# FFN pipeline rebalanced: low-half split on GpSimd, rotary angles on VectorE, down-projection one slot later, gate-weight selector matmul widened to 128 rows

A Trainium2 kernel in raw Bass, reviewed for correctness before it was run.

## The reference

~~~python
import numpy as np
import jax
import jax.numpy as jnp
def _softmax(x, axis=-1):
    return jax.nn.softmax(x, axis=axis)
def _gelu(x):
    return jax.nn.gelu(x, approximate=True)
def _silu(x):
    return jax.nn.silu(x)
def _sigmoid(x):
    return jax.nn.sigmoid(x)
def _layernorm(x, axis=-1, eps=1e-05):
    m = jnp.mean(x, axis=axis, keepdims=True)
    v = jnp.var(x, axis=axis, keepdims=True)
    return (x - m) / jnp.sqrt(v + eps)
def _scatter_add(tgt, idx, src, axis=0):
    return tgt.at[idx].add(src)
def _segment_sum(src, seg, n):
    return jax.ops.segment_sum(src, seg, n)
kernel_name = 'mk_macaron_d1_jaxref_r8_3621d6'
def setup_inputs(seed: int=0):
    np.random.seed(seed)
    _w = jnp.asarray
    def _L0_attn_setup():
        import jax, jax.numpy as jnp
        import numpy as np
        B, N, DE, H, DH = (2, 128, 128, 16, 64)
        DK = H * DH
        MIN_EXP = -30.0
        EPS = 0.0001
        key = jax.random.key(seed)
        ks = jax.random.split(key, 8)
        def g(i, shape, sc=1.0):
            return jax.random.normal(ks[i], shape, jnp.float32) * sc
        freqs = 10000.0 ** (-np.arange(DH // 2, dtype=np.float64) / (DH // 2))
        omega = jnp.asarray(np.tile(freqs[None, :], (H, 1)), jnp.float32)
        return {'x': g(0, (B, N, DE)), 'Wq': g(1, (DE, 2 * DK), 1.0 / np.sqrt(DE)), 'Wk': g(2, (DE, 2 * DK), 1.0 / np.sqrt(DE)), 'Wv': g(3, (DE, 2 * DK), 1.0 / np.sqrt(DE)), 'Wo': g(4, (2 * DK, DE), 1.0 / np.sqrt(2 * DK)), 'omega': omega, 'mu_raw': g(5, (H,)) - 2.0, 'sigma_raw': g(6, (H,)), 'eta_raw': jnp.ones((H,), jnp.float32), 'gamma_raw': jnp.ones((H,), jnp.float32), 'tau': jnp.ones((H,), jnp.float32), 'nu_raw': jnp.ones((H,), jnp.float32) * 4.0}
    _L0_attn_in = _L0_attn_setup()
    def _L0_ffn_setup():
        import jax, jax.numpy as jnp
        import numpy as np
        B, S, D = (4, 256, 128)
        E, K = (8, 2)
        H = 176
        key = jax.random.key(seed)
        kx, kr, k1, k2, k3 = jax.random.split(key, 5)
        s = 0.02
        return {'x': jax.random.normal(kx, (B, S, D), dtype=jnp.float32), 'w_router': jax.random.normal(kr, (E, D), dtype=jnp.float32) * s, 'w1': jax.random.normal(k1, (E, D, H), dtype=jnp.float32) * s, 'w2': jax.random.normal(k2, (E, H, D), dtype=jnp.float32) * s, 'w3': jax.random.normal(k3, (E, D, H), dtype=jnp.float32) * s}
    _L0_ffn_in = _L0_ffn_setup()
    _d = {'L0_attn_x': _L0_attn_in['x'], 'L0_attn_Wq': _L0_attn_in['Wq'], 'L0_attn_Wk': _L0_attn_in['Wk'], 'L0_attn_Wv': _L0_attn_in['Wv'], 'L0_attn_Wo': _L0_attn_in['Wo'], 'L0_attn_omega': _L0_attn_in['omega'], 'L0_attn_mu_raw': _L0_attn_in['mu_raw'], 'L0_attn_sigma_raw': _L0_attn_in['sigma_raw'], 'L0_attn_eta_raw': _L0_attn_in['eta_raw'], 'L0_attn_gamma_raw': _L0_attn_in['gamma_raw'], 'L0_attn_tau': _L0_attn_in['tau'], 'L0_attn_nu_raw': _L0_attn_in['nu_raw'], 'L0_ffn_w_router': _L0_ffn_in['w_router'], 'L0_ffn_w1': _L0_ffn_in['w1'], 'L0_ffn_w2': _L0_ffn_in['w2'], 'L0_ffn_w3': _L0_ffn_in['w3']}
    _x0 = _d['L0_attn_x']
    _d['L0_attn_x'] = jax.random.normal(jax.random.fold_in(jax.random.key(seed), 1), (8, 512, 128), dtype=_x0.dtype)
    del _x0
    return _d
def reference(L0_attn_x, L0_attn_Wq, L0_attn_Wk, L0_attn_Wv, L0_attn_Wo, L0_attn_omega, L0_attn_mu_raw, L0_attn_sigma_raw, L0_attn_eta_raw, L0_attn_gamma_raw, L0_attn_tau, L0_attn_nu_raw, L0_ffn_w_router, L0_ffn_w1, L0_ffn_w2, L0_ffn_w3):
    def _L0_attn_ref(x, Wq, Wk, Wv, Wo, omega, mu_raw, sigma_raw, eta_raw, gamma_raw, tau, nu_raw):
        import jax, jax.numpy as jnp
        import numpy as np
        B, N, DE, H, DH = (2, 128, 128, 16, 64)
        DK = H * DH
        MIN_EXP = -30.0
        EPS = 0.0001
        B_, N_, _ = x.shape
        H_, d_half = omega.shape
        DH_ = 2 * d_half
        DKt = H_ * DH_
        def cproj(W):
            z = x @ W
            D = W.shape[1] // 2
            zc = jax.lax.complex(z[..., :D], z[..., D:])
            return zc.reshape(B_, N_, H_, DH_)
        q, k, v = (cproj(Wq), cproj(Wk), cproj(Wv))
        om = jnp.concatenate([omega, -omega], axis=-1)
        t = jnp.arange(N_, dtype=jnp.float32)
        ang = t[:, None, None] * om[None]
        phase = jax.lax.complex(jnp.cos(ang), jnp.sin(ang))
        qr = q * phase[None]
        kr = k * phase[None]
        mu = jax.nn.sigmoid(mu_raw) + EPS
        dt = jnp.abs(t[:, None] - t[None, :])
        E = jnp.exp(jnp.clip(-mu[:, None, None] * dt[None], MIN_EXP, 0.0))
        s = jnp.einsum('bihd,bjhd->bhij', qr, jnp.conj(kr)).real
        qn = (q.real ** 2 + q.imag ** 2).sum(-1).transpose(0, 2, 1)
        kn = (k.real ** 2 + k.imag ** 2).sum(-1).transpose(0, 2, 1)
        sigma_sq = jax.nn.softplus(sigma_raw)
        eta_sq = jax.nn.softplus(eta_raw)
        gamma_sq = jax.nn.softplus(gamma_raw)
        V = (sigma_sq / (2.0 * mu))[:, None, None] * (1.0 - E * E) + (eta_sq + gamma_sq)[:, None, None]
        maha = jnp.maximum(qn[..., None] + (E * E)[None] * kn[:, :, None, :] - 2.0 * E[None] * s, 0.0) / V[None]
        nu = jax.nn.softplus(nu_raw)
        coef = (-0.5 * tau * (nu + DH_))[None, :, None, None]
        logits = coef * jnp.log1p(maha / nu[None, :, None, None]) - 0.5 * DH_ * jnp.log(V)[None]
        causal = t[:, None] >= t[None, :]
        logits = jnp.where(causal[None, None], logits, -jnp.inf)
        A = jax.nn.softmax(logits, axis=-1)
        out = jnp.einsum('bhij,bjhd->bihd', A.astype(v.dtype), v)
        y = jnp.concatenate([out.real.reshape(B_, N_, DKt), out.imag.reshape(B_, N_, DKt)], axis=-1)
        return y @ Wo
    def _L0_ffn_ref(x, w_router, w1, w2, w3):
        import jax, jax.numpy as jnp
        import numpy as np
        B, S, D = (4, 256, 128)
        E, K = (8, 2)
        H = 176
        bsz, seqlen, dim = x.shape
        xf = x.reshape(-1, dim)
        scores = jax.nn.softmax(xf @ w_router.T, axis=-1)
        expert_weights, expert_indices = jax.lax.top_k(scores, K)
        h = jax.nn.silu(jnp.einsum('td,edh->eth', xf, w1)) * jnp.einsum('td,edh->eth', xf, w3)
        y = jnp.einsum('eth,ehd->etd', h, w2)
        y_t = jnp.swapaxes(y, 0, 1)
        sel = jnp.take_along_axis(y_t, expert_indices[:, :, None], axis=1)
        out = jnp.sum(expert_weights[:, :, None] * sel, axis=1)
        return out.reshape(bsz, seqlen, dim)
    x = L0_attn_x
    x = x + 0.5 * _L0_ffn_ref(_layernorm(x, axis=-1), L0_ffn_w_router, L0_ffn_w1, L0_ffn_w2, L0_ffn_w3)
    x = x + _L0_attn_ref(_layernorm(x, axis=-1), L0_attn_Wq, L0_attn_Wk, L0_attn_Wv, L0_attn_Wo, L0_attn_omega, L0_attn_mu_raw, L0_attn_sigma_raw, L0_attn_eta_raw, L0_attn_gamma_raw, L0_attn_tau, L0_attn_nu_raw)
    x = x + 0.5 * _L0_ffn_ref(_layernorm(x, axis=-1), L0_ffn_w_router, L0_ffn_w1, L0_ffn_w2, L0_ffn_w3)
    return x
_drawn_inputs = setup_inputs
def setup_inputs(seed=0):
    import zlib
    import numpy as np
    out = dict(_drawn_inputs(seed))
    spreads = {'L0_attn_eta_raw': (1.0, 0.6),
     'L0_attn_gamma_raw': (1.0, 0.6),
     'L0_attn_tau': (1.0, 0.2),
     'L0_attn_nu_raw': (4.0, 0.6)}
    factors = {'L0_ffn_w_router': 8.0, 'L0_ffn_w1': 8.0, 'L0_ffn_w2': 8.0, 'L0_ffn_w3': 8.0}
    for name, (base, spread) in spreads.items():
        noise = np.random.default_rng([zlib.crc32(name.encode()), seed]).standard_normal(out[name].shape)
        drawn = base * np.exp(spread * noise) if base else spread * noise
        out[name] = jnp.asarray(drawn.astype(out[name].dtype))
    for name, factor in factors.items():
        out[name] = (out[name] * factor).astype(out[name].dtype)
    return out
~~~

## The kernel before

This version passed the check below.

Parts that the change does not touch are left out, as marked.

~~~python
from contextlib import ExitStack
import numpy as np
import concourse.bass as bass
from concourse import mybir
F32 = mybir.dt.float32
F32R = mybir.dt.float32r
ALU = mybir.AluOpType
ACT = mybir.ActivationFunctionType
AX = mybir.AxisListType
P = 128
D = 128
B, N = 8, 512
TILES = N // P
TT = B * TILES
H, DH = 16, 64
NE, FH = 8, 176
HC = NE * FH // P
LN_EPS = 1e-5
MU_EPS = 1e-4
MIN_EXP = -30.0
MASKED = -1e18
COEF_MIN = 1e-20
HIGHEST = 3.0e38
OFF = {0: 0, 2: 128, 3: 512, 1: 1024}
ORDER = (0, 2, 3, 1)
SW = 1280
(NEG_MU, NEG_A, A_PLUS_B, LAM_SCALE, NEG_LN_NU, INV_COEF, COEF, NEG_NU_A, NEG_COEF, U_MIN) = range(10)
NPAR = 10
TWO_PI_HI, TWO_PI_MID = 6.28125, 0.0019350051879882812
TWO_PI_LO = float(2 * np.pi - TWO_PI_HI - TWO_PI_MID)
ROUND_MAGIC = 12582912.0
PI_BELOW = 3.1415925
def wait(eng, sem, value):
    if not (isinstance(value, int) and value <= 0):
        eng.wait_ge(sem, value)
def apart(eng, passed):
    eng.sem_inc(passed, 1)
def mm3(pe, out, lhs, rhs, start, stop):
    pe.matmul(out, lhs[1], rhs[0], start=start, stop=False)
    pe.matmul(out, lhs[0], rhs[1], start=False, stop=False)
# ... lines 41 to 60 left out
def setup_phase(nc, s):
    with ExitStack() as ctx:
        sb = lambda name, shape, dt=F32: ctx.enter_context(nc.sbuf_tensor(name, shape, dt))
        sem = lambda name: ctx.enter_context(nc.semaphore(name))
# ... lines 65 to 80 left out
        GROUP = N // P
# ... lines 82 to 122 left out
        def _(a):
# ... lines 124 to 131 left out
            for g in range(H // GROUP):
                cols = slice(g * N, (g + 1) * N)
                a.wait_ge(wv_t, g + 1)
                a.activation(wvT[:, cols], turn_bank[g % 2], ACT.Copy).then_inc(wv_sb, 1)
                a.wait_ge(wp_mm, g + 1)
                a.activation(s.wp[0][:, cols], prod_bank[g % 2], ACT.Copy).then_inc(wp_hi, 1)
            a.wait_ge(ffn_in, 64)
            a.activation(s.w2s[0][:], w2_raw[:], ACT.Copy).then_inc(hi_done, 1)
            for k in range(2):
                a.activation(s.w13[0][:, k * HC * P:(k + 1) * HC * P], w13_raw[:, k], ACT.Copy).then_inc(hi_done, 1)
            a.activation(s.wr[0][:], wr_raw[:], ACT.Copy).then_inc(hi_done, 1)
        @block.vector
        def _(v):
            count = [0]
            def step(ins):
                count[0] += 1
                ins.then_inc(dve, 1)
                v.wait_ge(dve, count[0])
            v.memset(s.ones[:], 1.0)
            v.wait_ge(small_in, 32)
# ... lines 152 to 205 left out
            for g in range(H // GROUP):
                cols = slice(g * N, (g + 1) * N)
                v.wait_ge(wp_hi, g + 1)
                v.tensor_tensor(s.wp[1][:, cols], prod_bank[g % 2], s.wp[0][:, cols].bitcast(F32),
                                ALU.subtract).then_inc(wp_lo, 1)
            for k in range(2):
                cols = slice(k * HC * P, (k + 1) * HC * P)
                v.wait_ge(hi_done, k + 2)
                v.tensor_tensor(s.w13[1][:, cols], w13_raw[:, k], s.w13[0][:, cols].bitcast(F32),
                                ALU.subtract).then_inc(lo_done, 1)
            v.wait_ge(hi_done, 4)
            v.tensor_tensor(s.wr[1][:], wr_raw[:], s.wr[0][:].bitcast(F32), ALU.subtract).then_inc(lo_done, 1)
        @block.gpsimd
        def _(g):
            g.wait_ge(hi_done, 1)
            g.tensor_tensor(s.w2s[1][:], w2_raw[:], s.w2s[0][:].bitcast(F32), ALU.subtract).then_inc(lo_done, 1)
def norm_phase(nc, s, tag, route):
    with ExitStack() as ctx:
        sb = lambda name, shape, dt=F32: ctx.enter_context(nc.sbuf_tensor(f"{name}_{tag}", shape, dt))
        sem = lambda name: ctx.enter_context(nc.semaphore(f"{name}_{tag}"))
# ... lines 226 to 230 left out
        DEEP = 4
        xn = sb("xn", [P, DEEP, TILES, P])
        dve, root_done = sem("dve_chain"), sem("root_done")
        shift_done, xn_act = sem("shift_done"), sem("xn_act")
        BY_DVE = TILES // 2
        var_done, xn_done, xt_done, xhi_done, xlo_done = (sem(n) for n in (
            "var_done", "xn_done", "xt_done", "xhi_done", "xlo_done"))
        score_in, exp_done, w_done, wt_done = (sem(n) for n in ("score_in", "exp_done", "w_done", "wt_done"))
        wt_copied = (sem("wt_copied_act"), sem("wt_copied_dve"))
        if route:
            e_s = sb("e_s", [P, TT, NE])
            sm = sb("sm", [P, 3, TT])
            logitT = sb("logitT", [NE, 2, N])
            pick = sb("pick", [P, 2, TT, NE])
            rest = sb("rest", [P, TT, NE])
            hi_r = sb("hi_r", [P, TT, NE], F32R)
            w16 = sb("w16", [P, TT, 2 * NE])
            sel_raw = sb("sel_raw", [2 * NE, HC * P])
            sel_in, sel_done = sem("sel_in"), sem("sel_done")
            product_done, product_sb, turned = sem("product_done"), sem("product_sb"), sem("turned")
        banks = (s.pS[:, 0:N], s.pS[:, N:2 * N], s.pQK[:, 0:N], s.pQK[:, N:2 * N])
        product_bank = (s.p5[0:NE, :], s.p6[0:NE, :])
        weight_bank = (s.pS[0:2 * NE, 0:N], s.pS[0:2 * NE, N:2 * N], s.p5[0:2 * NE, :], s.p6[0:2 * NE, :])
        logits = s.p7[:, 0:TT * NE].rearrange("p (t e) -> p t e", e=NE)
        flat = lambda t: t.rearrange("p a b -> p (a b)")
        block = ctx.enter_context(nc.Block())
        if route:
            @block.sync
            def _(sp):
                sp.dma_start(sel_raw[:], s.sel).then_inc(sel_in, 16)
        @block.tensor
        def _(pe):
            def turn(i, k):
                pe.wait_ge(xn_done, i * DEEP + k + 1)
                pe.wait_ge(xn_act, i * DEEP + k + 1)
                wait(pe, xlo_done, i * DEEP)
                for q in range(TILES):
                    last = pe.transpose(banks[k][:, q * P:(q + 1) * P], xn[:, k, q], s.ident[:])
                last.then_inc(xt_done, 1)
            def product(c):
                toks = slice(c * N, (c + 1) * N)
                pe.wait_ge(xlo_done, c + 1)
                wait(pe, product_sb, c - 1)
                mm3(pe, product_bank[c % 2], (s.wr[0][:], s.wr[1][:]), (s.xT[0][:, toks], s.xT[1][:, toks]),
                    True, True).then_inc(product_done, 1)
            def turn_product(c):
                pe.wait_ge(product_sb, c + 1)
                for k in range(TILES):
                    last = pe.transpose(logits[:, c * TILES + k], logitT[:, c % 2, k * P:(k + 1) * P],
                                        s.ident[0:NE, 0:NE])
                last.then_inc(turned, 1)
            if not route:
                with nc.tensor.Fori(0, B // DEEP) as i:
                    for k in range(DEEP):
                        turn(i, k)
            else:
                for c in range(B + DEEP):
                    if c < B:
# ... lines 289 to 294 left out
                for c in range(B):
                    if c >= 4:
                        pe.wait_ge(wt_copied[c % 2], c // 2 - 1)
                    for k in range(TILES):
                        last = pe.transpose(weight_bank[c % 4][:, k * P:(k + 1) * P],
                                            w16[:, c * TILES + k, :], s.ident[:])
                    last.then_inc(wt_done, 1)
        @block.scalar
        def _(a):
            a.wait_ge(var_done, 1)
            a.activation(root[:], var[:], ACT.Sqrt).then_inc(root_done, 1)
            nc.scalar.preload_act_table_set("natural_log_exp_and_others")
            def normalise(i, k):
                for q in range(BY_DVE, TILES):
                    t = (i * DEEP + k) * TILES + q
                    last = a.activation(xn[:, k, q], s.x_sb[:, bass.ds(t, 1), :].rearrange("p a d -> p (a d)"),
                                        ACT.Identity, bias=shift[:, bass.ds(t, 1)], scale=rstd[:, bass.ds(t, 1)])
                last.then_inc(xn_act, 1)
            def high(i, k):
                a.wait_ge(xt_done, i * DEEP + k + 1)
                a.activation(s.xT[0][:, bass.ds((i * DEEP + k) * N, N)], banks[k], ACT.Copy).then_inc(xhi_done, 1)
            a.wait_ge(shift_done, 1)
            if not route:
                with nc.scalar.Fori(0, B // DEEP) as i:
                    a.wait_ge(xt_done, i * DEEP)
                    for k in range(DEEP):
# ... lines 321 to 323 left out
            else:
                a.wait_ge(sel_in, 16)
                a.activation(s.selr[:], sel_raw[:], ACT.Copy).then_inc(sel_done, 1)
                for c in range(B + DEEP - 1):
                    if c < B and c % DEEP == 0:
                        wait(a, xt_done, c)
                        for k in range(DEEP):
                            normalise(c // DEEP, k)
                    if c < B:
                        high(c // DEEP, c % DEEP)
                    if c >= DEEP - 1:
                        q = c - DEEP + 1
                        a.wait_ge(product_done, q + 1)
                        wait(a, turned, q - 1)
                        a.activation(logitT[:, q % 2], product_bank[q % 2], ACT.Copy).then_inc(product_sb, 1)
                a.wait_ge(score_in, 1)
                a.activation(e_s[:], e_s[:], ACT.Exp).then_inc(exp_done, 1)
                for c in range(0, B, 2):
                    a.wait_ge(wt_done, c + 1)
                    a.activation(s.wT[:, c * N:(c + 1) * N], weight_bank[c % 4], ACT.Copy).then_inc(wt_copied[0], 1)
        @block.vector
        def _(v):
            count = [0]
            def step(ins):
                count[0] += 1
                ins.then_inc(dve, 1)
                v.wait_ge(dve, count[0])
            v.tensor_scalar(var[:], s.mv[:, :, 1], LN_EPS, None, ALU.add).then_inc(var_done, 1)
            v.wait_ge(root_done, 1)
            step(v.reciprocal(rstd[:], root[:]))
            step(v.tensor_tensor(tmp[:], rstd[:], rstd[:], ALU.mult))
            step(v.tensor_tensor(tmp[:], tmp[:], var[:], ALU.mult))
            step(v.tensor_scalar(tmp[:], tmp[:], -0.5, 1.5, ALU.mult, ALU.add))
            step(v.tensor_tensor(rstd[:], rstd[:], tmp[:], ALU.mult))
            v.scalar_tensor_tensor(shift[:], s.mv[:, :, 0], -1.0, rstd[:], ALU.mult, ALU.mult).then_inc(shift_done, 1)
            def normalise(i, k):
                for q in range(BY_DVE):
                    t = (i * DEEP + k) * TILES + q
                    last = v.tensor_scalar(xn[:, k, q], s.x_sb[:, bass.ds(t, 1), :].rearrange("p a d -> p (a d)"),
                                           s.mv[:, bass.ds(t, 1), 0], rstd[:, bass.ds(t, 1)],
                                           ALU.subtract, ALU.mult)
                last.then_inc(xn_done, 1)
            def low(i, k):
                v.wait_ge(xhi_done, i * DEEP + k + 1)
                cols = bass.ds((i * DEEP + k) * N, N)
                v.tensor_tensor(s.xT[1][:, cols], banks[k], s.xT[0][:, cols].bitcast(F32),
                                ALU.subtract).then_inc(xlo_done, 1)
            with nc.vector.Fori(0, B // DEEP) as i:
                v.wait_ge(xt_done, i * DEEP)
                for k in range(DEEP):
                    normalise(i, k)
                for k in range(DEEP):
                    low(i, k)
            if route:
                v.wait_ge(turned, B)
                wide = lambda t: t.unsqueeze(2).broadcast_to([P, TT, NE])
                step(v.tensor_reduce(sm[:, 0], logits, AX.X, ALU.max))
                v.tensor_tensor(e_s[:], logits, wide(sm[:, 0]), ALU.subtract).then_inc(score_in, 1)
                v.wait_ge(exp_done, 1)
                step(v.tensor_reduce(sm[:, 1], e_s[:], AX.X, ALU.add))
                step(v.reciprocal(sm[:, 2], sm[:, 1]))
                step(v.tensor_tensor(e_s[:], e_s[:], wide(sm[:, 2]), ALU.mult))
                prio = s.prio[:].unsqueeze(1).broadcast_to([P, TT, NE])
                for k, src in enumerate((e_s, rest)):
                    step(v.tensor_reduce(sm[:, 0], src[:], AX.X, ALU.max))
                    step(v.tensor_tensor(pick[:, k], src[:], wide(sm[:, 0]), ALU.is_equal))
                    step(v.tensor_tensor(pick[:, k], pick[:, k], prio, ALU.mult))
                    step(v.tensor_reduce(sm[:, 1], pick[:, k], AX.X, ALU.max))
                    step(v.tensor_tensor(pick[:, k], pick[:, k], wide(sm[:, 1]), ALU.is_equal))
                    if k == 0:
                        step(v.scalar_tensor_tensor(flat(rest[:]), flat(pick[:, 0]), -2.0, flat(e_s[:]),
                                                    ALU.mult, ALU.add))
                step(v.tensor_tensor(pick[:, 0], pick[:, 0], pick[:, 1], ALU.add))
                step(v.tensor_tensor(e_s[:], e_s[:], pick[:, 0], ALU.mult))
                step(v.tensor_copy(hi_r[:], e_s[:]))
                step(v.tensor_copy(w16[:, :, 0:NE], hi_r[:].bitcast(F32)))
                v.tensor_tensor(w16[:, :, NE:2 * NE], e_s[:], hi_r[:].bitcast(F32),
                                ALU.subtract).then_inc(w_done, 1)
                for c in range(1, B, 2):
                    v.wait_ge(wt_done, c + 1)
                    v.tensor_copy(s.wT[:, c * N:(c + 1) * N], weight_bank[c % 4]).then_inc(wt_copied[1], 1)
def ffn_phase(nc, s, tag, last_phase, rotary):
    with ExitStack() as ctx:
        sb = lambda name, shape, dt=F32: ctx.enter_context(nc.sbuf_tensor(f"{name}_{tag}", shape, dt))
        sem = lambda name: ctx.enter_context(nc.semaphore(f"{name}_{tag}"))
        silu = sb("silu", [P, 2, N])
        gated = sb("gated", [P, 2, N])
        hid = sb("hid", [P, 2, N])
        hid_hi = sb("hid_hi", [P, 2, N], F32R)
        hid_lo = sb("hid_lo", [P, 2, N], F32R)
        yT = sb("yT", [P, N])
        stats = sb("stats", [P, TILES, 6])
        mean_var = sb("mean_var", [P, TILES, 2])
        aggr_done, pe_passed, dve_passed = sem("aggr_done"), sem("pe_passed"), sem("dve_passed")
        guw_done, silu_done, gated_done, hid_done, hi_done, lo_done = (sem(n) for n in (
            "guw_done", "silu_done", "gated_done", "hid_done", "hi_done", "lo_done"))
        y_slot, y_out, y_turned, x_done, stat_done, stored = (sem(n) for n in (
            "y_slot", "y_out", "y_turned", "x_done", "stat_done", "stored"))
        g_bank = (s.pS[:, 0:N], s.pQK[:, 0:N])
        u_bank = (s.pS[:, N:2 * N], s.pQK[:, N:2 * N])
        w_bank = (s.pS[:, 2 * N:3 * N], s.p5[:])
        y_bank = (s.p6[:], s.p7[:])
        SLOTS = 2 * HC
        COPY, TURN, ADD, STATS, AGGR, KEEP, AHEAD = range(7)
        if rotary:
            omega = sb("omega", [P, 4])
            t_row = sb("t_row", [P, N])
            ang = sb("ang", [P, 4, N])
            turns = sb("turns", [P, 2, 4, N])
            reduced = sb("reduced", [P, 2, 4, N])
            pool, angle_in, angles, trig_done, trig_neg, trig_out = (sem(n) for n in (
                "pool_chain", "angle_in", "angles", "trig_done", "trig_neg", "trig_out"))
        block = ctx.enter_context(nc.Block())
        def slots(eng, body):
            for u in range(AHEAD):
                body(0, u, False, False)
            with eng.Fori(0, B // 2 - 1) as i:
                for u in range(AHEAD, SLOTS + AHEAD):
                    body(i, u, False, u >= HC)
            for u in range(AHEAD, SLOTS):
                body(B // 2 - 1, u, True, u >= HC)
        @block.tensor
        def _(pe):
            def products(i, u):
                e, k, c, par = i * SLOTS + u, u % HC, i * 2 + u // HC, u % 2
                hid_cols = slice(k * P, (k + 1) * P)
                up_cols = slice((HC + k) * P, (HC + k + 1) * P)
                toks = bass.ds(c * N, N)
                xT = (s.xT[0][:, toks], s.xT[1][:, toks])
                wait(pe, silu_done, e - 1)
                mm3(pe, g_bank[par], tuple(w[:, hid_cols] for w in s.w13), xT, True, True)
                wait(pe, gated_done, e - 1)
                mm3(pe, u_bank[par], tuple(w[:, up_cols] for w in s.w13), xT, True, True)
                wait(pe, hid_done, e - 1)
                apart(pe, pe_passed)
                pe.matmul(w_bank[par], s.selr[:, hid_cols], s.wT[:, toks],
                          start=True, stop=True).then_inc(guw_done, 1)
            products(0, 0)
            products(0, 1)
            def turn(c, par):
                pe.wait_ge(y_out, c + 1)
                for k in range(TILES):
                    last = pe.transpose(y_bank[par][:, k * P:(k + 1) * P], yT[:, k * P:(k + 1) * P], s.ident[:])
                last.then_inc(y_turned, 1)
            def body(i, u, end, before):
                e, k, c, par = i * SLOTS + u, u % HC, i * 2 + u // HC, u % 2
                if not (end and u + 2 >= SLOTS):
                    products(i, u + 2)
                pe.wait_ge(lo_done, e + 1)
                if k == 0:
                    wait(pe, x_done, c - 1)
                mm3(pe, y_bank[(u // HC) % 2], tuple(w[:, k * P:(k + 1) * P] for w in s.w2s),
                    (hid_hi[:, par], hid_lo[:, par]), k == 0, k == HC - 1).then_inc(y_slot, 1)
                if before and k == TURN:
                    turn(c - 1, (u // HC - 1) % 2)
            slots(nc.tensor, body)
            turn(B - 1, 1)
        @block.scalar
        def _(a):
            def do_silu(i, u):
                e, par = i * SLOTS + u, u % 2
                a.wait_ge(guw_done, e + 1)
                wait(a, gated_done, e - 1)
                a.activation(silu[:, par], g_bank[par], ACT.Silu).then_inc(silu_done, 1)
            def copy_out(c, par):
                a.wait_ge(y_slot, (c + 1) * HC)
                wait(a, y_turned, c)
                a.activation(yT[:], y_bank[par], ACT.Copy, scale=0.5).then_inc(y_out, 1)
            def body(i, u, end, before):
                e, k, c, par = i * SLOTS + u, u % HC, i * 2 + u // HC, u % 2
                if not (end and u + 1 == SLOTS):
                    do_silu(i, u + 1)
                a.wait_ge(hid_done, e + 1)
                wait(a, y_slot, e - 1)
                a.activation(hid_hi[:, par], hid[:, par], ACT.Copy).then_inc(hi_done, 1)
                if before and k == COPY:
                    copy_out(c - 1, (u // HC - 1) % 2)
                if rotary and end and u == AHEAD:
                    a.wait_ge(angles, 1)
                    a.activation(reduced[:, 1], reduced[:, 1], ACT.Sin).then_inc(trig_done, 1)
                    a.activation(turns[:, 0], reduced[:, 0], ACT.Sin).then_inc(trig_done, 1)
            do_silu(0, 0)
            slots(nc.scalar, body)
            copy_out(B - 1, 1)
        @block.vector
        def _(v):
            def gate(i, u):
                e, par = i * SLOTS + u, u % 2
                v.wait_ge(silu_done, e + 1)
                v.tensor_tensor(gated[:, par], u_bank[par], silu[:, par], ALU.mult).then_inc(gated_done, 1)
            def body(i, u, end, before):
                e, k, c, par = i * SLOTS + u, u % HC, i * 2 + u // HC, u % 2
                v.wait_ge(gated_done, e + 1)
                v.tensor_tensor(hid[:, par], w_bank[par], gated[:, par], ALU.mult).then_inc(hid_done, 1)
                if not (end and u + 1 == SLOTS):
                    gate(i, u + 1)
                v.wait_ge(hi_done, e + 1)
                wait(v, y_slot, e - 1)
                v.tensor_tensor(hid_lo[:, par], hid[:, par], hid_hi[:, par].bitcast(F32),
                                ALU.subtract).then_inc(lo_done, 1)
                if before and ADD <= k <= KEEP:
                    finish(c - 1, (u // HC - 1) % 2, k)
            def finish(c, par, part):
                if part == ADD:
                    v.wait_ge(y_turned, c + 1)
                    xc = s.x_sb[:, bass.ds(c * TILES, TILES), :]
                    v.tensor_tensor(xc, y_bank[par].rearrange("p (a b) -> p a b", a=TILES), xc,
                                    ALU.add).then_inc(x_done, 1)
                elif last_phase:
                    return
                elif part == STATS:
                    v.wait_ge(x_done, c + 1)
                    apart(v, dve_passed)
                    for k in range(TILES):
                        last = v.bn_stats(stats[:, k, :],
                                          s.x_sb[:, bass.ds(c * TILES + k, 1), :].rearrange("p a d -> p (a d)"))
                    last.then_inc(stat_done, 1)
                elif part == AGGR:
                    v.wait_ge(stat_done, c + 1)
                    apart(v, dve_passed)
                    for k in range(TILES):
                        last = v.bn_aggr(mean_var[:, k, :], stats[:, k, :])
                    last.then_inc(aggr_done, 1)
                elif part == KEEP:
                    v.wait_ge(aggr_done, c + 1)
                    v.tensor_copy(s.mv[:, bass.ds(c * TILES, TILES), :], mean_var[:])
            gate(0, 0)
            slots(nc.vector, body)
            for part in (ADD, STATS, AGGR, KEEP):
                finish(B - 1, 1, part)
        if rotary:
            @block.gpsimd
            def _(g):
                count = [0]
                def step(ins):
                    count[0] += 1
                    ins.then_inc(pool, 1)
                    g.wait_ge(pool, count[0])
                g.wait_ge(angle_in, 32)
                for k in range(4):
                    last = g.tensor_scalar(ang[:, k], t_row[:], omega[:, k:k + 1], None, ALU.mult)
                step(last)
                for k, quarter in enumerate((0.0, 0.25)):
                    step(g.tensor_scalar(turns[:, k], ang[:], float(1 / (2 * np.pi)), quarter, ALU.mult, ALU.add))
                    step(g.tensor_scalar(turns[:, k], turns[:, k], ROUND_MAGIC, ROUND_MAGIC, ALU.add, ALU.subtract))
                    src = ang[:]
                    whole = reduced[:, 1] if k == 0 else turns[:, 0]
                    for part in (TWO_PI_HI, TWO_PI_MID, TWO_PI_LO):
                        step(g.tensor_scalar(whole, turns[:, k], -part, None, ALU.mult))
                        step(g.tensor_tensor(reduced[:, k], src, whole, ALU.add))
                        src = reduced[:, k]
                    step(g.tensor_scalar(reduced[:, k], reduced[:, k], float(np.pi / 2) * k, PI_BELOW,
                                         ALU.add, ALU.min))
                    last = g.tensor_scalar(reduced[:, k], reduced[:, k], -PI_BELOW, None, ALU.max)
                    if k == 0:
                        step(last)
                last.then_inc(angles, 1)
                g.wait_ge(trig_done, 2)
                g.tensor_scalar(turns[:, 1], turns[:, 0], -1.0, None, ALU.mult).then_inc(trig_neg, 1)
            @block.sync
            def _(sp):
                sp.dma_start(omega[:], s.omega).then_inc(angle_in, 16)
                sp.dma_start(t_row[:], s.t_row.partition_broadcast(P)).then_inc(angle_in, 16)
                sp.wait_ge(trig_done, 2)
                sp.wait_ge(trig_neg, 1)
                cosine, sine, neg_sine = reduced[:, 1], turns[:, 0], turns[:, 1]
                for k, tables in enumerate(((cosine,) * 4, (sine, neg_sine, neg_sine, sine))):
                    for quarter, table in enumerate(tables):
                        for q in range(4):
                            sp.dma_start(s.trig_d[k, :, quarter].rearrange("(g q) d t -> q d g t", q=4)[q],
                                         table[32 * q:32 * q + 32]).then_inc(trig_out, 16)
                sp.wait_ge(trig_out, 32 * 16)
        if last_phase:
            @block.sync
            def _(sp):
                for c in range(B):
                    sp.wait_ge(x_done, c + 1)
                    sp.dma_start(s.out.rearrange("b (i p) d -> p b i d", p=P)[:, c],
                                 s.x_sb[:, c * TILES:(c + 1) * TILES, :]).then_inc(stored, 16)
                sp.wait_ge(stored, 16 * B)
def attention_phase(nc, s):
    PAIRS = H * B
    with ExitStack() as ctx:
        sb = lambda name, shape, dt=F32: ctx.enter_context(nc.sbuf_tensor(name, shape, dt))
        sem = lambda name: ctx.enter_context(nc.semaphore(name))
# ... lines 609 to 637 left out
        S = {n: sem(n) for n in names.split()}
# ... lines 639 to 644 left out
        FIRST, LEAD = -2, 5
# ... lines 646 to 659 left out
        FRONT, EXP, LN, LAM, MASK = 1, 2, 3, 4, 5
        def building(part, i, r):
            if r % B != part:
                return None
# ... lines 664 to 768 left out
        def _(a):
            def build(part, i, off):
                h, par = i * 2 + off, off % 2
                if part == EXP:
                    a.wait_ge(S["w_in"], h * 16 + 16)
                    wait(a, S["qk_done"], (h - 1) * B)
                    a.activation(wqk[par][0][:], wqk_raw[:], ACT.Copy).then_inc(S["w_hi"], 1)
                    a.wait_ge(S["arg_done"], h + 1)
                    a.activation(decay[par][:], decay[par][:], ACT.Exp).then_inc(S["decay_done"], 1)
# ... lines 778 to 805 left out
            def turned_out(i, r):
                n = i * 16 + r
                wait(a, S["tr_done"], n + 1)
                wait(a, S["av_done"], n - 1)
                a.activation(probT[r % 2][:], s.pS[:, 0:SW], ACT.Copy).then_inc(S["trc_done"], 1)
            def logs(i, r):
                n, par = i * 16 + r, parity(r)
# ... lines 813 to 850 left out
        def _(g):
            def build(i, off):
# ... lines 853 to 855 left out
                g.tensor_scalar(lam[par][:], lam[par][:], hp[par][:, LAM_SCALE:LAM_SCALE + 1],
                                hp[par][:, NEG_LN_NU:NEG_LN_NU + 1], ALU.mult, ALU.add).then_inc(S["lam0_done"], 1)
            def rotate(i, r):
                n = i * 16 + r
                wait(g, S["cos_done"], n + 1)
                wait(g, S["crossed_in"], 32 * (n + 1))
                wait(g, S["s_done"], n)
                g.tensor_tensor(rot[:], by_cos[:], crossed[:], ALU.add).then_inc(S["rot_done"], 1)
            def spread(i, r):
                n, par = i * 16 + r, parity(r)
# ... lines 866 to 880 left out
        def _(v):
            def build_front(i, off):
                h, par = i * 2 + off, off % 2
                wait(v, S["norm_done"], (h - 1) * B)
                v.tensor_copy(hp[par][:], s.params[:, bass.ds(h, 1), :].rearrange("p a c -> p (a c)")).then_inc(S["hp_done"], 1)
                v.wait_ge(S["hp_done"], h + 1)
                v.tensor_scalar(decay[par][:], s.dist[:], hp[par][:, NEG_MU:NEG_MU + 1], MIN_EXP,
                                ALU.mult, ALU.max).then_inc(S["arg_done"], 1)
            def build_weights(i, off):
                h, par = i * 2 + off, off % 2
                v.wait_ge(S["w_hi"], h + 1)
                wait(v, S["qk_done"], (h - 1) * B)
                v.tensor_tensor(wqk[par][1][:], wqk_raw[:], wqk[par][0][:].bitcast(F32),
                                ALU.subtract).then_inc(S["w_lo"], 1)
            def build_back(i, off):
                h, par = i * 2 + off, off % 2
                v.wait_ge(S["lam0_done"], h + 1)
                diag = lam[par][:, near(0)]
                v.scalar_tensor_tensor(diag, s.upper[:], hp[par][:, INV_COEF:INV_COEF + 1], diag,
                                       ALU.mult, ALU.add).then_inc(S["lam_done"], 1)
            def peaks(i, r):
                n, par = i * 16 + r, parity(r)
# ... lines 903 to 912 left out
            def distances(i, r):
                n, par = i * 16 + r, parity(r)
                wait(v, S["s_done"], n + 1)
                wait(v, S["ek_done"], n + 1)
                v.scalar_tensor_tensor(s.pS[:, 0:SW], s.pS[:, 0:SW], -2.0, ek[:], ALU.mult, ALU.add).then_inc(S["w_done"], 1)
                wait(v, S["w_done"], n + 1)
                wait(v, S["zred_done"], n)
                v.tensor_tensor(u[:], s.pS[:, 0:SW], decay[par][:], ALU.mult).then_inc(S["t_done"], 1)
            def query_norms(i, r):
# ... lines 922 to 924 left out
                v.tensor_scalar(qnorm[:, r % 2, :], s.p5[:, 0:TILES], hp[par][:, NEG_NU_A:NEG_NU_A + 1], None,
                                ALU.subtract).then_inc(S["qn_done"], 1)
            def inverse(i, r):
                v.wait_ge(S["exp_done"], i * 16 + r + 1)
# ... lines 929 to 976 left out
def program(nc, args, out):
    with ExitStack() as ctx:
        sb = lambda name, shape, dt=F32: ctx.enter_context(nc.sbuf_tensor(name, shape, dt))
        ps = lambda name, shape: ctx.enter_context(nc.psum_tensor(name, shape, F32))
        s = Shared(args, out)
        s.trig_d = nc.dram_tensor("trig_d", [2, H, 4, DH // 2, N], F32, kind="Internal").ap()
        s.x_sb = sb("x_sb", [P, TT, D])
        s.xT = [sb(f"xT_{h}", [P, B * N], F32R) for h in ("hi", "lo")]
        s.mv = sb("mv", [P, TT, 2])
        s.w13 = [sb(f"w13_{h}", [P, 2 * HC * P], F32R) for h in ("hi", "lo")]
        s.w2s = [sb(f"w2_{h}", [P, HC * P], F32R) for h in ("hi", "lo")]
        s.wr = [sb(f"wr_{h}", [P, NE], F32R) for h in ("hi", "lo")]
        s.wp = [sb(f"wp_{h}", [P, H * P], F32R) for h in ("hi", "lo")]
        s.params = sb("params", [P, H, NPAR])
        s.ident = sb("ident", [P, P])
        s.ones = sb("ones", [P, P])
        s.dist = sb("dist", [P, SW])
        s.upper = sb("upper", [P, P])
        s.prio = sb("prio", [P, NE])
        s.pS = ps("pS", [P, 3 * N])
        s.pQK = ps("pQK", [P, 2 * N])
        s.pV = ps("pV", [P, 2 * N])
        s.p5, s.p6, s.p7 = s.pV[:, 0:N], s.pV[:, N:2 * N], ps("p7", [P, N])
        setup_phase(nc, s)
        for layer in range(2):
            with (nc.sbuf_tensor(f"wT{layer}", [2 * NE, B * N], F32R) as wT,
                  nc.sbuf_tensor(f"selr{layer}", [2 * NE, HC * P], F32R) as selr):
                s.wT, s.selr = wT, selr
                norm_phase(nc, s, f"n{layer}", True)
                ffn_phase(nc, s, f"f{layer}", layer == 1, layer == 0)
            if layer == 0:
                norm_phase(nc, s, "na", False)
                attention_phase(nc, s)
def kernel(**inputs):
    import concourse.bacc as bacc
    from concourse.bass_utils import run_bass_kernel_spmd
    a = {k[3:]: np.asarray(v) for k, v in inputs.items()}
    c = np.ascontiguousarray
    def heads(w):
        return w.reshape(D, 2, H, DH).transpose(2, 0, 1, 3).reshape(H, D, 2 * DH)
    row, col = np.arange(P)[:, None], np.arange(N)[None, :]
    dist = np.zeros((P, SW), np.float32)
    for tile, off in OFF.items():
        w = (tile + 1) * P
        dist[:, off:off + w] = np.abs(tile * P + row - col[:, :w])
    unit = np.arange(NE * FH)[None, :] // FH
    arrays = {
        "x": c(a["attn_x"]),
        "wqk": c(np.concatenate([heads(a["attn_Wq"]), heads(a["attn_Wk"])], axis=2)),
        "wv": c(heads(a["attn_Wv"])),
        "wo": c(a["attn_Wo"].reshape(2, H, DH, D).transpose(1, 0, 2, 3).reshape(H, 2 * DH, D)),
        "omega": c(a["attn_omega"].reshape(4, P).T),
        "head_vec": c(np.stack([a["attn_" + n] for n in (
            "mu_raw", "sigma_raw", "eta_raw", "gamma_raw", "nu_raw", "tau")])),
        "w_router": c(a["ffn_w_router"].T),
        "w1": c(a["ffn_w1"]), "w3": c(a["ffn_w3"]), "w2": c(a["ffn_w2"].reshape(NE * FH, D)),
        "t_row": np.arange(N, dtype=np.float32),
        "ident_d": np.eye(P, dtype=np.float32),
        "dist_d": dist,
        "upper_d": np.where(np.arange(P)[None, :] > row, MASKED, 0.0).astype(np.float32),
        "prio_d": NE - np.arange(NE, dtype=np.float32),
        "sel": c((unit == np.arange(2 * NE)[:, None] % NE).astype(np.float32)),
    }
    nc = bacc.Bacc("TRN2", target_bir_lowering=False, num_devices=1)
    args = {n: nc.dram_tensor(f"in_{n}", v.shape, F32, kind="ExternalInput").ap() for n, v in arrays.items()}
    out = nc.dram_tensor("out_x", (B, N, D), F32, kind="ExternalOutput").ap()
    program(nc, args, out)
    r = run_bass_kernel_spmd(nc, [{f"in_{n}": v for n, v in arrays.items()}], core_ids=[0])
    return r.results[0]["out_x"]
~~~

## The change

The change takes load off VectorE's critical chain in the FFN. GpSimd now computes `hid_lo`, TensorE runs each down-projection one slot later so that it does not stall, and the chunk epilogue moves by one slot to match. The rotary angle reduction leaves GpSimd and becomes small VectorE steps, one group of 128 frequencies at a time, spread over the FFN slots. The selector matmul contracts over all 128 partitions, with `wT` cleared first and `sel` padded with zero rows.

~~~diff
--- before.py
+++ after.py
@@ -244,10 +244,10 @@
             pick = sb("pick", [P, 2, TT, NE])
             rest = sb("rest", [P, TT, NE])
             hi_r = sb("hi_r", [P, TT, NE], F32R)
             w16 = sb("w16", [P, TT, 2 * NE])
-            sel_raw = sb("sel_raw", [2 * NE, HC * P])
-            sel_in, sel_done = sem("sel_in"), sem("sel_done")
+            sel_raw = sb("sel_raw", [P, HC * P])
+            sel_in, sel_done, cleared = sem("sel_in"), sem("sel_done"), sem("cleared")
             product_done, product_sb, turned = sem("product_done"), sem("product_sb"), sem("turned")
         banks = (s.pS[:, 0:N], s.pS[:, N:2 * N], s.pQK[:, 0:N], s.pQK[:, N:2 * N])
         product_bank = (s.p5[0:NE, :], s.p6[0:NE, :])
         weight_bank = (s.pS[0:2 * NE, 0:N], s.pS[0:2 * NE, N:2 * N], s.p5[0:2 * NE, :], s.p6[0:2 * NE, :])
@@ -257,8 +257,13 @@
         if route:
             @block.sync
             def _(sp):
                 sp.dma_start(sel_raw[:], s.sel).then_inc(sel_in, 16)
+            @block.gpsimd
+            def _(g):
+                for c in range(B):
+                    last = g.memset(s.wT[:, c * N:(c + 1) * N].bitcast(F32), 0.0)
+                last.then_inc(cleared, 1)
         @block.tensor
         def _(pe):
             def turn(i, k):
                 pe.wait_ge(xn_done, i * DEEP + k + 1)
@@ -335,13 +340,14 @@
                         q = c - DEEP + 1
                         a.wait_ge(product_done, q + 1)
                         wait(a, turned, q - 1)
                         a.activation(logitT[:, q % 2], product_bank[q % 2], ACT.Copy).then_inc(product_sb, 1)
+                a.wait_ge(cleared, 1)
                 a.wait_ge(score_in, 1)
                 a.activation(e_s[:], e_s[:], ACT.Exp).then_inc(exp_done, 1)
                 for c in range(0, B, 2):
                     a.wait_ge(wt_done, c + 1)
-                    a.activation(s.wT[:, c * N:(c + 1) * N], weight_bank[c % 4], ACT.Copy).then_inc(wt_copied[0], 1)
+                    a.activation(s.wT[0:2 * NE, c * N:(c + 1) * N], weight_bank[c % 4], ACT.Copy).then_inc(wt_copied[0], 1)
         @block.vector
         def _(v):
             count = [0]
             def step(ins):
@@ -378,8 +384,9 @@
                 v.wait_ge(turned, B)
                 wide = lambda t: t.unsqueeze(2).broadcast_to([P, TT, NE])
                 step(v.tensor_reduce(sm[:, 0], logits, AX.X, ALU.max))
                 v.tensor_tensor(e_s[:], logits, wide(sm[:, 0]), ALU.subtract).then_inc(score_in, 1)
+                v.wait_ge(cleared, 1)
                 v.wait_ge(exp_done, 1)
                 step(v.tensor_reduce(sm[:, 1], e_s[:], AX.X, ALU.add))
                 step(v.reciprocal(sm[:, 2], sm[:, 1]))
                 step(v.tensor_tensor(e_s[:], e_s[:], wide(sm[:, 2]), ALU.mult))
@@ -400,9 +407,9 @@
                 v.tensor_tensor(w16[:, :, NE:2 * NE], e_s[:], hi_r[:].bitcast(F32),
                                 ALU.subtract).then_inc(w_done, 1)
                 for c in range(1, B, 2):
                     v.wait_ge(wt_done, c + 1)
-                    v.tensor_copy(s.wT[:, c * N:(c + 1) * N], weight_bank[c % 4]).then_inc(wt_copied[1], 1)
+                    v.tensor_copy(s.wT[0:2 * NE, c * N:(c + 1) * N], weight_bank[c % 4]).then_inc(wt_copied[1], 1)
 def ffn_phase(nc, s, tag, last_phase, rotary):
     with ExitStack() as ctx:
         sb = lambda name, shape, dt=F32: ctx.enter_context(nc.sbuf_tensor(f"{name}_{tag}", shape, dt))
         sem = lambda name: ctx.enter_context(nc.semaphore(f"{name}_{tag}"))
@@ -413,9 +420,9 @@
         hid_lo = sb("hid_lo", [P, 2, N], F32R)
         yT = sb("yT", [P, N])
         stats = sb("stats", [P, TILES, 6])
         mean_var = sb("mean_var", [P, TILES, 2])
-        aggr_done, pe_passed, dve_passed = sem("aggr_done"), sem("pe_passed"), sem("dve_passed")
+        aggr_done, dve_passed = sem("aggr_done"), sem("dve_passed")
         guw_done, silu_done, gated_done, hid_done, hi_done, lo_done = (sem(n) for n in (
             "guw_done", "silu_done", "gated_done", "hid_done", "hi_done", "lo_done"))
         y_slot, y_out, y_turned, x_done, stat_done, stored = (sem(n) for n in (
             "y_slot", "y_out", "y_turned", "x_done", "stat_done", "stored"))
@@ -423,17 +430,19 @@
         u_bank = (s.pS[:, N:2 * N], s.pQK[:, N:2 * N])
         w_bank = (s.pS[:, 2 * N:3 * N], s.p5[:])
         y_bank = (s.p6[:], s.p7[:])
         SLOTS = 2 * HC
-        COPY, TURN, ADD, STATS, AGGR, KEEP, AHEAD = range(7)
+        COPY, TURN, ADD, STATS, AGGR, KEEP, AHEAD = range(1, 8)
         if rotary:
             omega = sb("omega", [P, 4])
             t_row = sb("t_row", [P, N])
-            ang = sb("ang", [P, 4, N])
+            ang = sb("ang", [P, N])
+            whole = sb("whole", [P, N])
             turns = sb("turns", [P, 2, 4, N])
             reduced = sb("reduced", [P, 2, 4, N])
-            pool, angle_in, angles, trig_done, trig_neg, trig_out = (sem(n) for n in (
-                "pool_chain", "angle_in", "angles", "trig_done", "trig_neg", "trig_out"))
+            chain, angle_in, trig_done, trig_neg, trig_out = (sem(n) for n in (
+                "trig_chain", "angle_in", "trig_done", "trig_neg", "trig_out"))
+            ANGLE_STEPS = 15
         block = ctx.enter_context(nc.Block())
         def slots(eng, body):
             for u in range(AHEAD):
                 body(0, u, False, False)
@@ -452,32 +461,36 @@
                 xT = (s.xT[0][:, toks], s.xT[1][:, toks])
                 wait(pe, silu_done, e - 1)
                 mm3(pe, g_bank[par], tuple(w[:, hid_cols] for w in s.w13), xT, True, True)
                 wait(pe, gated_done, e - 1)
+                wait(pe, hid_done, e - 1)
                 mm3(pe, u_bank[par], tuple(w[:, up_cols] for w in s.w13), xT, True, True)
-                wait(pe, hid_done, e - 1)
-                apart(pe, pe_passed)
                 pe.matmul(w_bank[par], s.selr[:, hid_cols], s.wT[:, toks],
                           start=True, stop=True).then_inc(guw_done, 1)
+            def down(i, u):
+                e, k, c, par = i * SLOTS + u, u % HC, i * 2 + u // HC, u % 2
+                pe.wait_ge(lo_done, e + 1)
+                if k == 0:
+                    wait(pe, x_done, c - 1)
+                mm3(pe, y_bank[(u // HC) % 2], tuple(w[:, k * P:(k + 1) * P] for w in s.w2s),
+                    (hid_hi[:, par], hid_lo[:, par]), k == 0, k == HC - 1).then_inc(y_slot, 1)
             products(0, 0)
             products(0, 1)
             def turn(c, par):
                 pe.wait_ge(y_out, c + 1)
                 for k in range(TILES):
                     last = pe.transpose(y_bank[par][:, k * P:(k + 1) * P], yT[:, k * P:(k + 1) * P], s.ident[:])
                 last.then_inc(y_turned, 1)
             def body(i, u, end, before):
-                e, k, c, par = i * SLOTS + u, u % HC, i * 2 + u // HC, u % 2
+                k, c = u % HC, i * 2 + u // HC
                 if not (end and u + 2 >= SLOTS):
                     products(i, u + 2)
-                pe.wait_ge(lo_done, e + 1)
-                if k == 0:
-                    wait(pe, x_done, c - 1)
-                mm3(pe, y_bank[(u // HC) % 2], tuple(w[:, k * P:(k + 1) * P] for w in s.w2s),
-                    (hid_hi[:, par], hid_lo[:, par]), k == 0, k == HC - 1).then_inc(y_slot, 1)
+                if u > 0:
+                    down(i, u - 1)
                 if before and k == TURN:
                     turn(c - 1, (u // HC - 1) % 2)
             slots(nc.tensor, body)
+            down(B // 2 - 1, SLOTS - 1)
             turn(B - 1, 1)
         @block.scalar
         def _(a):
             def do_silu(i, u):
@@ -498,32 +511,70 @@
                 a.activation(hid_hi[:, par], hid[:, par], ACT.Copy).then_inc(hi_done, 1)
                 if before and k == COPY:
                     copy_out(c - 1, (u // HC - 1) % 2)
                 if rotary and end and u == AHEAD:
-                    a.wait_ge(angles, 1)
+                    a.wait_ge(chain, 4 * ANGLE_STEPS)
                     a.activation(reduced[:, 1], reduced[:, 1], ACT.Sin).then_inc(trig_done, 1)
                     a.activation(turns[:, 0], reduced[:, 0], ACT.Sin).then_inc(trig_done, 1)
             do_silu(0, 0)
             slots(nc.scalar, body)
             copy_out(B - 1, 1)
+        @block.gpsimd
+        def _(g):
+            def body(i, u, end, before):
+                e, par = i * SLOTS + u, u % 2
+                g.wait_ge(hi_done, e + 1)
+                wait(g, y_slot, e - 1)
+                g.tensor_tensor(hid_lo[:, par], hid[:, par], hid_hi[:, par].bitcast(F32),
+                                ALU.subtract).then_inc(lo_done, 1)
+                if rotary and end and u == SLOTS - 1:
+                    g.wait_ge(trig_done, 2)
+                    g.tensor_scalar(turns[:, 1], turns[:, 0], -1.0, None, ALU.mult).then_inc(trig_neg, 1)
+            slots(nc.gpsimd, body)
         @block.vector
         def _(v):
             def gate(i, u):
                 e, par = i * SLOTS + u, u % 2
                 v.wait_ge(silu_done, e + 1)
                 v.tensor_tensor(gated[:, par], u_bank[par], silu[:, par], ALU.mult).then_inc(gated_done, 1)
+            def angle(done, g, j):
+                if j > 0:
+                    v.wait_ge(chain, done + j)
+                wrapped = lambda k: reduced[:, k, bass.ds(g, 1), :].rearrange("p a t -> p (a t)")
+                if j == 0:
+                    op = v.tensor_scalar(ang[:], t_row[:], omega[:, bass.ds(g, 1)], None, ALU.mult)
+                else:
+                    k, part = divmod(j - 1, 7)
+                    if part == 0:
+                        op = v.tensor_scalar(whole[:], ang[:], float(1 / (2 * np.pi)), 0.25 * k, ALU.mult, ALU.add)
+                    elif part == 1:
+                        op = v.tensor_scalar(whole[:], whole[:], ROUND_MAGIC, ROUND_MAGIC, ALU.add, ALU.subtract)
+                    elif part < 5:
+                        size = (TWO_PI_HI, TWO_PI_MID, TWO_PI_LO)[part - 2]
+                        op = v.scalar_tensor_tensor(wrapped(k), whole[:], -size, ang[:] if part == 2 else wrapped(k),
+                                                    ALU.mult, ALU.add)
+                    elif part == 5:
+                        op = v.tensor_scalar(wrapped(k), wrapped(k), float(np.pi / 2) * k, PI_BELOW, ALU.add, ALU.min)
+                    else:
+                        op = v.tensor_scalar(wrapped(k), wrapped(k), -PI_BELOW, None, ALU.max)
+                op.then_inc(chain, 1)
             def body(i, u, end, before):
                 e, k, c, par = i * SLOTS + u, u % HC, i * 2 + u // HC, u % 2
                 v.wait_ge(gated_done, e + 1)
+                wait(v, lo_done, e - 1)
                 v.tensor_tensor(hid[:, par], w_bank[par], gated[:, par], ALU.mult).then_inc(hid_done, 1)
                 if not (end and u + 1 == SLOTS):
                     gate(i, u + 1)
-                v.wait_ge(hi_done, e + 1)
-                wait(v, y_slot, e - 1)
-                v.tensor_tensor(hid_lo[:, par], hid[:, par], hid_hi[:, par].bitcast(F32),
-                                ALU.subtract).then_inc(lo_done, 1)
                 if before and ADD <= k <= KEEP:
                     finish(c - 1, (u // HC - 1) % 2, k)
+                if rotary and not end:
+                    if u < AHEAD:
+                        if u == 0:
+                            v.wait_ge(angle_in, 32)
+                        for j in range(3 * u, min(3 * u + 3, ANGLE_STEPS)):
+                            angle(0, 0, j)
+                    elif u - AHEAD < ANGLE_STEPS:
+                        angle((i + 1) * ANGLE_STEPS, i + 1, u - AHEAD)
             def finish(c, par, part):
                 if part == ADD:
                     v.wait_ge(y_turned, c + 1)
                     xc = s.x_sb[:, bass.ds(c * TILES, TILES), :]
@@ -551,36 +602,8 @@
             slots(nc.vector, body)
             for part in (ADD, STATS, AGGR, KEEP):
                 finish(B - 1, 1, part)
         if rotary:
-            @block.gpsimd
-            def _(g):
-                count = [0]
-                def step(ins):
-                    count[0] += 1
-                    ins.then_inc(pool, 1)
-                    g.wait_ge(pool, count[0])
-                g.wait_ge(angle_in, 32)
-                for k in range(4):
-                    last = g.tensor_scalar(ang[:, k], t_row[:], omega[:, k:k + 1], None, ALU.mult)
-                step(last)
-                for k, quarter in enumerate((0.0, 0.25)):
-                    step(g.tensor_scalar(turns[:, k], ang[:], float(1 / (2 * np.pi)), quarter, ALU.mult, ALU.add))
-                    step(g.tensor_scalar(turns[:, k], turns[:, k], ROUND_MAGIC, ROUND_MAGIC, ALU.add, ALU.subtract))
-                    src = ang[:]
-                    whole = reduced[:, 1] if k == 0 else turns[:, 0]
-                    for part in (TWO_PI_HI, TWO_PI_MID, TWO_PI_LO):
-                        step(g.tensor_scalar(whole, turns[:, k], -part, None, ALU.mult))
-                        step(g.tensor_tensor(reduced[:, k], src, whole, ALU.add))
-                        src = reduced[:, k]
-                    step(g.tensor_scalar(reduced[:, k], reduced[:, k], float(np.pi / 2) * k, PI_BELOW,
-                                         ALU.add, ALU.min))
-                    last = g.tensor_scalar(reduced[:, k], reduced[:, k], -PI_BELOW, None, ALU.max)
-                    if k == 0:
-                        step(last)
-                last.then_inc(angles, 1)
-                g.wait_ge(trig_done, 2)
-                g.tensor_scalar(turns[:, 1], turns[:, 0], -1.0, None, ALU.mult).then_inc(trig_neg, 1)
             @block.sync
             def _(sp):
                 sp.dma_start(omega[:], s.omega).then_inc(angle_in, 16)
                 sp.dma_start(t_row[:], s.t_row.partition_broadcast(P)).then_inc(angle_in, 16)
@@ -998,10 +1021,10 @@
         s.pV = ps("pV", [P, 2 * N])
         s.p5, s.p6, s.p7 = s.pV[:, 0:N], s.pV[:, N:2 * N], ps("p7", [P, N])
         setup_phase(nc, s)
         for layer in range(2):
-            with (nc.sbuf_tensor(f"wT{layer}", [2 * NE, B * N], F32R) as wT,
-                  nc.sbuf_tensor(f"selr{layer}", [2 * NE, HC * P], F32R) as selr):
+            with (nc.sbuf_tensor(f"wT{layer}", [P, B * N], F32R) as wT,
+                  nc.sbuf_tensor(f"selr{layer}", [P, HC * P], F32R) as selr):
                 s.wT, s.selr = wT, selr
                 norm_phase(nc, s, f"n{layer}", True)
                 ffn_phase(nc, s, f"f{layer}", layer == 1, layer == 0)
             if layer == 0:
@@ -1034,9 +1057,9 @@
         "ident_d": np.eye(P, dtype=np.float32),
         "dist_d": dist,
         "upper_d": np.where(np.arange(P)[None, :] > row, MASKED, 0.0).astype(np.float32),
         "prio_d": NE - np.arange(NE, dtype=np.float32),
-        "sel": c((unit == np.arange(2 * NE)[:, None] % NE).astype(np.float32)),
+        "sel": c(((unit == np.arange(P)[:, None] % NE) & (np.arange(P)[:, None] < 2 * NE)).astype(np.float32)),
     }
     nc = bacc.Bacc("TRN2", target_bir_lowering=False, num_devices=1)
     args = {n: nc.dram_tensor(f"in_{n}", v.shape, F32, kind="ExternalInput").ap() for n, v in arrays.items()}
     out = nc.dram_tensor("out_x", (B, N, D), F32, kind="ExternalOutput").ap()
~~~

## The check

The check is the build for the chip, then a run in the instruction-level simulator with its race detector on. The run must end, and the outputs must be finite and agree with the reference within bounds. The ways it can end:

A. it passes
B. a data race: two accesses to the same memory (SBUF, PSUM or DRAM) that nothing orders, a PSUM bank conflict among them
C. a semaphore race: a wait that different increments can meet, or an increment or clear that is not ordered with a wait and can change what the wait sees
D. deadlock or hang: instructions wait on each other for ever, whether the build finds the cycle, the simulator stops, or the run times out
E. NaN or inf turns up in an output or on the way
F. wrong values: finite, but they differ from the reference by more than the check allows
G. a read of memory that was never written or still holds another tile's data, or an access out of bounds
H. the build refuses the kernel: no space, an operand or instruction that the hardware rules do not allow, or a check of the builder such as low-precision accumulation
I. the chip stops the program with an error

## The review, before the run

**Slot schedule.** `range(1, 8)` gives COPY=1, TURN=2, ADD=3, STATS=4, AGGR=5, KEEP=6, AHEAD=7, and SLOTS=22. The prologue covers slots 0–6. Three trips cover u=7..28, and the tail covers u=7..21 with i=3. Each of the 88 slots is visited once. The trip's last u has k=6=KEEP, so chunk 2i+1 finishes inside the trip.

**TensorE order.** `body` issues `products(u+2)` and then `down(u-1)`. Slot 0 is skipped and `down(B // 2 - 1, SLOTS - 1)` closes the tail, so `y_slot` reaches 88. This meets `copy_out(B - 1, 1)`, which waits for 88.

**Deadlock.**
- `products(e+1)` needs silu, gate and hid of slot e-1.
- `down(e-2)` follows it and needs lo of e-2.
- ACT's hi(e) and GpSimd's lo(e) need `y_slot >= e-1`, which is `down(e-2)`.
- DVE's hid(e) needs `lo_done >= e-1`. Every one of these edges points backwards.
- With b=11c, `copy_out(c-1)` at slot b+1 waits for `down(b-1)`, issued in TensorE body b. The turn is in body b+2 and ADD is in DVE body b+3. No cycle.

**`hid`.** DVE writes it; ACT and GpSimd read it. The new `wait(v, lo_done, e - 1)` covers both readers of slot e-2, because GpSimd first waits `hi_done`.

**`hid_hi`, `hid_lo`.** TensorE waits `lo_done >= e+1`, which implies hi. Overwriting waits `y_slot >= e-1`, so `down(e-2)` and the lo it depended on are finished.

**PSUM.** The g, u, w and y pairs occupy eight separate banks. `w_bank` is still guarded, since `wait(pe, hid_done, e - 1)` merely moved ahead of the u product. Dropping `pe_passed` loses no ordering, since no wait in the visible code names it. `y_bank` reuse waits `x_done >= c-1`, the ADD of chunk c-2.

**`wT`.** GpSimd clears all 128 rows and the last memset increments `cleared`. ACT and DVE both wait for it before writing rows 0:16. TensorE reads `wT` only in the next block. The `sel` rows from 16 up are zero, so the extra contraction adds exact zeros. No unwritten rows are read.

**Space.** A 16-row tensor already reserved its bytes on all partitions, so widening `wT`, `selr` and `sel_raw` costs nothing. The angle scratch shrinks: `ang` goes from 8 KiB to 2 KiB per partition, and `whole` adds 2 KiB.

**Angles.** Group 0 runs j=0..14 over slots 0–4. Groups 1–3 run at u=7..21 of the three trips. That makes 60 increments against `a.wait_ge(chain, 4 * ANGLE_STEPS)`. Each step j>0 waits `done + j`, which closes the same-engine read-after-write hazard that the Trainium skill's "VectorE: DVE Perf Modes" warns about. The next group's j=0 overwrites `ang`, whose last reader is j=10, already waited on. `bass.ds(i + 1, 1)` reaches 3 in a dimension of 4. `angle_in` is awaited at its full 32.

**Angle numerics.** The order is the old one: round, subtract three parts of 2π, add the quarter, clamp. The fused multiply-then-add does the same fp32 work. The Sin input stays within ±3.1415925.

**Trig tail.** `turns[:, 1]` is written only after `trig_done` reaches 2, in GpSimd's last slot. Sync waits for both semaphores before storing.

**GpSimd rules.** It touches no PSUM here; the Trainium skill's "PSUM — Partial Sum Buffer" forbids that. A float32r output of a GpSimd subtract already existed in setup for `w2s[1]`. No GpSimd instruction reads another's output.

**Least trusted place.** `g.memset(s.wT[...].bitcast(F32), 0.0)` writes a float32r matmul operand through a plain fp32 view. The other visible writers of float32r operands write them as float32r. A builder check that producers must round could refuse it, although zero is exactly representable. No line shown settles this. A lesser doubt is register use from the extra dynamic offsets in DVE's loop.

Chances: A 0.70, B 0.05, C 0.03, D 0.04, E 0.01, F 0.03, G 0.01, H 0.12, I 0.01.

Forecast: A

## The result

The version passed the check. It also gave the right result on a Trainium2 chip.

## Why

No run with a part left out is shown, so the explanation rests on counting in the code. Every slip named below is not run.

**`hid` now has a second reader on another engine.** DVE writes `hid[:, par]` for slot e, and GpSimd reads it for `hid_lo`. The buffer was last used by slot e-2. The ordering line is `wait(v, lo_done, e - 1)`, which means the low halves of slots 0 to e-2 are complete.

The other chains do not supply this. `gated_done` for slot e goes back through `products(e)`, which TensorE issues after `down(e-4)`, so that path proves only lo(e-4). ACT issues `do_silu` for slot e after its high half of slot e-2, so ACT's read is covered but GpSimd's is not. Without the line, DVE could overwrite `hid` under GpSimd's read.

**`gated` lost a wait but kept its order.** DVE used to wait on `hi_done` in each slot, which also proved that its own `hid` multiply had finished. That wait has left DVE. `gate(e+1)` overwrites the buffer that the multiply of slot e-1 reads. It waits for silu(e+1), hence for `products(e+1)`, whose `wait(pe, hid_done, e - 1)` with its own index e+1 requires slots 0 to e-1.

**The epilogue constants had to move together.** With `range(1, 8)`, KEEP is 6 and AHEAD is 7, so a trip covers u=7 to 28 and finishes chunk 2i+1 at u=28. Had AHEAD stayed 6, that KEEP would fall on u=6 of the next trip, where `u >= HC` is false. The statistics of chunks 1, 3 and 5 would then never be kept for the next norm phase.

TURN must not come later than ADD. In code order, suppose DVE's ADD sat in body b+3 and TensorE's turn in body b+4. Before that turn, `products(b+6)` waits for the `hid` multiply of slot b+4, which DVE issues after its ADD. ADD would wait for the turn, the turn for that multiply, and neither would run. In the code ADD is one slot after TURN.

**The delayed down-projection stays acyclic.** TensorE body e issues `products(i, u + 2)` and then `down(i, u - 1)`. lo(e) needs `y_slot` at e-1, that is `down(e-2)`, issued in body e-1. The final `down(B // 2 - 1, SLOTS - 1)` brings `y_slot` to 88, which the last `copy_out` needs.

**The widened selector matmul adds zeros.** Rows 16 to 127 of `sel` are zero, and GpSimd clears all rows of `wT`. ACT and DVE both wait for `cleared` before writing rows 0 to 15. Without the memset, rows 16 to 127 of `wT` would be read without having been written; where such bytes are NaN, zero times NaN is NaN. The build accepted the memset through `.bitcast(F32)`, and the results were right.

**Angles.** Fifteen steps in four groups give the 60 increments ACT waits for. Each step after the first waits `done + j`. The whole-turn count is at most about 82, which is 7 bits. `TWO_PI_HI` is 201/32 and `TWO_PI_MID` is 2029/2^20, so the first two products are exact in fp32 whether or not the fused instruction rounds in between.

**Not settled.** The purpose of `apart(pe, pe_passed)` is not stated; the pass shows only that this kernel works without it. Whether the change is faster is not shown.

## On a chip

This version also gave the right result on a Trainium2 chip, so what stays open is timing: one correct run does not show that every ordering holds under other delays. The Trainium skill's "GPSIMD Engine Reference" says the Pool engine's cores do not wait for each other between instructions. No GpSimd instruction in the changed code reads another's output, and consumers on other engines wait on semaphores (for the seven earlier `wT` memsets, on the last one's increment), so the code gives no clear reason to expect a difference.

## The review in hindsight

The forecast was right. The deciding step was the trace of `hid`: "The new `wait(v, lo_done, e - 1)` covers both readers of slot e-2, because GpSimd first waits `hi_done`." Together with the slot and increment counts, it closed most of the places where moving work between engines could have failed.

There are three small gaps. The review never traced `gated` and `silu`, although DVE's old `hi_done` wait had also kept the reuse of `gated` in order. The order survives through `hid_done` on TensorE, but that needed showing. For `wT` the review noted that "the last memset increments `cleared`" without arguing why this covers the seven earlier memsets. "The fused multiply-then-add does the same fp32 work" was asserted; the short bit lengths of the count and the first two constants make those two products exact, and the third product is tiny.

The main doubt, the float32r clear through an fp32 view, was fairly marked as unsettled by the lines shown. The passing build closed it.

## What to carry to other kernels

When an instruction moves from one engine to another, list every buffer it reads or writes and find the wait that orders it against each other engine that writes or reads that buffer, the old engine included. Then list what the removed waits had also been ordering, and find a remaining chain for each. When pipeline stages shift by a slot, recount prologue, loop and tail with real numbers, since an epilogue part can fall into a slot whose condition skips it. When a contraction is padded with zero rows, the other operand's rows must be written too, because zero times NaN is NaN.
